# A change to a kernel

A Trainium2 kernel in raw Bass. Each change is traced through the code before it is run; then its result is given, and at the end why.

## The inputs

From the reference program:

~~~python
kernel_name = 'mk_xattn_ffn_d4_seqx_r8_1e4b64'
~~~

The reference program's inputs, by name, type and shape:

~~~text
x: float32 [4, 256, 256]
ctx_1024: float32 [4, 256, 128]
L0_xattn_Wq: float32 [256, 2048]
L0_xattn_Wk: float32 [128, 2048]
L0_xattn_Wv: float32 [128, 2048]
L0_xattn_Wo: float32 [2048, 256]
L0_xattn_gq: float32 [128]
L0_xattn_gk: float32 [128]
L0_ffn_w_gate: float32 [1024, 256]
L0_ffn_w_up: float32 [1024, 256]
L0_ffn_w_down: float32 [256, 1024]
L1_xattn_Wq: float32 [128, 128]
L1_xattn_bq: float32 [128]
L1_xattn_Wk: float32 [128, 128]
L1_xattn_bk: float32 [128]
L1_ffn_w_gate: float32 [1024, 256]
L1_ffn_w_up: float32 [1024, 256]
L1_ffn_w_down: float32 [256, 1024]
L2_xattn_Wq: float32 [256, 256]
L2_xattn_bq: float32 [256]
L2_xattn_Wk: float32 [128, 256]
L2_xattn_bk: float32 [256]
L2_xattn_Wv: float32 [128, 256]
L2_xattn_bv: float32 [256]
L2_xattn_Wkv_dca: float32 [128, 512]
L2_xattn_bkv_dca: float32 [512]
L2_xattn_qn_w: float32 [16]
L2_xattn_qn_b: float32 [16]
L2_xattn_kn_w: float32 [16]
L2_xattn_kn_b: float32 [16]
L2_xattn_kn_dca_w: float32 [16]
L2_xattn_kn_dca_b: float32 [16]
L2_xattn_Wo: float32 [256, 256]
L2_xattn_bo: float32 [256]
L2_ffn_lut: float32 [16]
L2_ffn_gate_idx: int32 [688, 256]
L2_ffn_up_idx: int32 [688, 256]
L2_ffn_down_idx: int32 [256, 688]
L3_xattn_in_proj_w: float32 [256, 128]
L3_xattn_conv_w: float32 [256, 1, 4]
L3_xattn_conv_b: float32 [256]
L3_xattn_x_proj_w: float32 [40, 256]
L3_xattn_dt_proj_w: float32 [256, 8]
L3_xattn_dt_proj_b: float32 [256]
L3_xattn_A_log: float32 [256, 16]
L3_xattn_D: float32 [256]
L3_ffn_SU_ug: float32 [256]
L3_ffn_SU_dp: float32 [1024]
L3_ffn_Wscale_ug: float32 [2048]
L3_ffn_Wscale_dp: float32 [256]
L3_ffn_W_up: float32 [1024, 256]
L3_ffn_W_gate: float32 [1024, 256]
L3_ffn_W_down: float32 [256, 1024]
~~~

## The kernel

This version passes the check below. Parts that the changes do not touch are left out, as marked.

~~~python
from contextlib import ExitStack
import concourse.bass as bass
from concourse import mybir
F32 = mybir.dt.float32
BF16 = mybir.dt.bfloat16
FP8 = mybir.dt.float8e4
I32 = mybir.dt.int32
U32 = mybir.dt.uint32
ALU = mybir.AluOpType
ACT = mybir.ActivationFunctionType
AX = mybir.AxisListType
P = 128
B, S, DIM, CDIM = 4, 256, 256, 128
T = B * S
NT = T // P
TPH = NT // 2
# ... lines 17 to 42 left out
def build(nc, a, out, stop=99):
    with ExitStack() as ctx:
# ... lines 45 to 48 left out
        PS = ctx.enter_context(nc.psum_tensor("PS", [P, 8, 512], F32))
# ... lines 50 to 223 left out
        ln_mv, ln_rstd, ln_xn, xn_free, ln_T, xnT_done = (
            sem(n) for n in ("ln_mv", "ln_rstd", "ln_xn", "xn_free", "ln_T", "xnT_done"))
# ... lines 226 to 246 left out
        guf_mm, siluf, gated, df_mm, df_add = (sem(n) for n in ("guf_mm", "siluf", "gated", "df_mm", "df_add"))
        kv2_mm, kv2_out, v2_done, var2, dev2 = (sem(n) for n in ("kv2_mm", "kv2_out", "v2_done", "var2", "dev2"))
        stk_f, stk_h, stk_r, stk_m, stk_done, stk_tr, stk_out, shift_set, v2_set = (
            sem(n) for n in ("stk_f", "stk_h", "stk_r", "stk_m", "stk_done", "stk_tr", "stk_out", "shift_set", "v2_set"))
# ... lines 251 to 257 left out
        TRANSPOSED = [0, 1, 4, 5, 6, 7, 8, 9, 10, 11, 13, 15]
# ... lines 259 to 261 left out
        def xn_read(n):
            if n in TRANSPOSED:
                return xnT_done, TRANSPOSED.index(n) + 1
# ... lines 265 to 279 left out
        def _(sp):
# ... lines 281 to 346 left out
            sp.wait_ge(df_add, 4 * 6)
# ... lines 348 to 463 left out
        def _(act):
            def ln_out(n):
                act.wait_ge(ln_T, TRANSPOSED.index(n) + 1)
                for k in range(KD):
                    last = act.copy(xnT[:, k, half_of(n) * HALF:(half_of(n) + 1) * HALF], bank(k))
                last.then_inc(xnT_done, 1)
# ... lines 470 to 474 left out
            for n in range(2):
                ln_out(n)
# ... lines 477 to 595 left out
                    act.activation(p1[b][:, q, :], bank(b)[:, q * S:(q + 1) * S], ACT.Exp,
                                   bias=nb1[:, b, q:q + 1], accum_out=ls1[:, b, q:q + 1]).then_inc(exp1, 1)
            def x_out(hf):
                act.wait_ge(xq_tr, hf + 1)
                act.copy(xqT[hf].rearrange("p k t -> p (k t)"), bank(hf).bitcast(BF16)).then_inc(xqT_done, 1)
            def hidden_out(tt):
                act.wait_ge(hq_tr, tt + 1)
                act.copy(hqT[tt % 2].rearrange("p c t -> p (c t)"), bank(1).bitcast(BF16)).then_inc(hqT_done, 1)
            x_out(0)
            for tt in range(NT):
                for nb in range(2):
                    i = 2 * tt + nb
                    act.wait_ge(gu0_mm, i + 1)
                    if i >= 2:
                        act.wait_ge(h0_done, i - 1)
                    act.activation(sg0[nb], bank(2 + nb), ACT.Silu).then_inc(silu0, 1)
                if 1 <= tt <= B:
                    act.wait_ge(at_tr, tt)
                    act.copy(AT[:, :, tt - 1, :], bank(0).rearrange("p (k q) -> p k q", k=2)).then_inc(at_out, 1)
                if tt == 1:
                    x_out(1)
                if tt >= 2:
                    hidden_out(tt - 2)
            for tt in (NT - 2, NT - 1):
                if tt == NT - 2:
                    ln_out(4)
                hidden_out(tt)
            ln_out(5)
            def heads_out2(b):
                act.wait_ge(co_tr, b + 1)
                act.copy(coT, bank(1).rearrange("p (k q) -> p k q", k=2)).then_inc(coT_done, 1)
            def deviations(j, n):
                act.wait_ge(var2, j + 1)
                act.activation(r2[:, 0:n, :], m2[:, 0:n, :], ACT.Sqrt).then_inc(dev2, 1)
            def keys_high(b):
                act.wait_ge(stk_f, b + 1)
                if b:
                    act.wait_ge(stk_tr, 4 * b)
                for at in (slice(0, 4, 3), slice(5, 6)):
                    n = 2 if at.step else 1
                    last = act.copy(kparts[:, :, at, :], kf2.unsqueeze(2).to_broadcast([P, 2 * H2, n, HD2]))
                last.then_inc(stk_h, 1)
            def keys_step(i):
                b = i // 4
                if i % 4 == 2 and b < B:
                    deviations(b, 3)
                if i % 4 == 3 and b < B:
                    keys_high(b)
                if i % 4 == 0 and b:
                    b -= 1
                    act.wait_ge(stk_r, b + 1)
                    act.copy(kparts[:, :, 1:5:3, :], ks2.unsqueeze(2).to_broadcast([P, 2 * H2, 2, HD2])).then_inc(stk_m, 1)
                if i % 4 in (1, 2) and b:
                    for c in range(2):
                        stack_out(b - 1, 2 * (i % 4 - 1) + c)
            def stack_out(j, c):
                b = j % B
                act.wait_ge(stk_tr, 4 * j + c + 1)
                src = bank(c % 2).bitcast(BF16)[0:STK, :].rearrange("p (h t) -> p h t", h=HPB)
                heads = slice(HPB * c, HPB * c + HPB)
                act.copy(ksT[:, heads, b * S:(b + 1) * S] if j < B else qsT[b % 2][:, heads, :], src).then_inc(stk_out, 1)
            def gate3(hf):
                act.wait_ge(ln_xn, 13 + 2 * hf)
                act.activation(sx, xn[:, :, :], ACT.Silu).then_inc(sx_done, 1)
            def ffn(f):
                for hf in range(2):
                    if f == 2:
                        for k in range(KD):
                            act.wait_ge(xh_mm, 2 * hf + k + 1)
                            act.activation(xhT[:, k, :], bank(k), ACT.Copy, scale=1.0 / DIM ** 0.5).then_inc(xh_out, 1)
                        if hf == 0:
                            gate3(1)
                    for c in range(FCH[f]):
                        i = CB[2 * f + hf] + c
                        rows = min(P, INTER2 - c * P) if f == 1 else P
                        act.wait_ge(guf_mm, i + 1)
                        if i >= 2:
                            act.wait_ge(gated, i - 1)
                        gain = ws3[:, FC + c:FC + c + 1] if f == 2 else 1.0
                        act.activation(sgf[i % 2][0:rows, :], bank(2 + i % 2)[0:rows, :], ACT.Silu, scale=gain).then_inc(siluf, 1)
                        if f == 0 and i == 0:
# ... lines 677 to 691 stand in the diff
            ffn(0)
            def stack_parts(b):
                j = B + b
                act.wait_ge(stk_f, B + b // 2 + 1)
                if b >= 2:
                    act.wait_ge(stk_tr, 4 * (j - 1))
                parts = stk[b % 2].rearrange("p t h (s d) -> p (t h) s d", s=6)
                wide = lambda v, n: v[:, 2 * b:2 * b + 2].rearrange("p t h d -> p (t h) d").unsqueeze(2).to_broadcast([P, 2 * H2, n, HD2])
                act.copy(parts[:, :, 0:3, :], wide(qf, 3)).then_inc(stk_h, 1)
                act.wait_ge(stk_r, j + 1)
                act.copy(parts[:, :, 3:5, :], wide(qs, 2)).then_inc(stk_m, 1)
            def maxima_out(b):
                act.wait_ge(mx_tr, b + 1)
                act.copy(mxT[b % 2], bank(0).bitcast(BF16)[0:STK, 0:S]).then_inc(mxT_done, 1)
            def lut_leaves(i, k):
                act.wait_ge(lut_bits, i + 1)
                used = 7 * i + (0, 0, 1, 3)[k]
                if used:
                    act.wait_ge(lut_pick, used)
                to = (w2[:, i * LP:(i + 1) * LP], lutC, lutD, lutC)[k]
                for dst, leaf in ((to, 2 * k), (lut_alt[k % 2], 2 * k + 1)):
                    last = act.activation(dst, lut_b0, ACT.Identity, scale=lutd[:, leaf:leaf + 1], bias=lut[:, 2 * leaf:2 * leaf + 1])
                last.then_inc(lut_leaf, 1)
            act.wait_ge(df_mm, 2 * TPH)
            stack_parts(0)
            for c in range(4):
                stack_out(B, c)
            stack_parts(1)
            maxima_out(0)
            for b in range(B):
                for h in range(H2):
                    i = b * H2 + h
                    act.wait_ge(st_mm, i + 1)
                    if i >= 3:
                        act.wait_ge(o2_mm, i - 2)
                    act.activation(pT2[i % 3].rearrange("p k q -> p (k q)"), bank(4 + i % 2), ACT.Exp,
                                   scale=float(HD2) ** -0.5).then_inc(exp2, 1)
                    piece, step = divmod(i - LUT_START, LUT_STEPS)
                    if piece >= 0 and 1 <= step <= 4:
                        lut_leaves(piece, step - 1)
                    if h < 4 and b + 1 < B:
                        stack_out(B + b + 1, h)
                    if b == 0 and h == LNT9:
                        ln_out(9)
                    if b == 0 and h == QNORM + 2:
                        deviations(B + 1, TPH)
                    if b + 2 < B and h == SPLIT2[b]:
                        stack_parts(b + 2)
                    if h == COT2 and b:
                        heads_out2(b - 1)
                    if h == SHIFT2 and b + 1 < B:
                        maxima_out(b + 1)
            act.wait_ge(lut_pick, 7 * LUT_PIECES)
            ln_out(10)
            ffn(1)
            ln_out(13)
            ffn(2)
        @block.vector
        def _(dve):
            chain = [0]
            base = [0]
            def link(ins):
                chain[0] += 1
                ins.then_inc(dvc, 1)
                dve.wait_ge(dvc, base[0] + chain[0])
            def layer_norm(n):
                layer_norm_stats(n)
                layer_norm_apply(n)
            def layer_norm_stats(n):
                t0 = TPH * half_of(n)
                for t in range(TPH):
                    last = dve.bn_stats(stats[:, t, :], X[:, t0 + t, :])
                link(last)
                for t in range(TPH):
                    last = dve.bn_aggr(mv[:, t, :], stats[:, t, :])
                last.then_inc(ln_mv, 1)
            def layer_norm_apply(n):
                t0 = TPH * half_of(n)
                dve.wait_ge(ln_rstd, n + 1)
                if n:
# ... lines 772 to 781 left out
            for n in range(2):
                layer_norm(n)
# ... lines 784 to 963 left out
            layer_norm(2)
# ... lines 965 to 1040 left out
            layer_norm(5)
# ... lines 1042 to 1044 left out
            layer_norm(6)
# ... lines 1046 to 1065 left out
            def queries(hf, part):
                half = slice(TPH * hf, TPH * hf + TPH)
                dst, heads = qf[:, half], rows_of(qf[:, half])
                if part == 0:
                    for i in range(2):
                        dve.wait_ge(q2_mm, 2 * hf + i + 1)
                        last = dve.tensor_tensor(dst[:, 2 * i:2 * i + 2].rearrange("p t h d -> p t (h d)"),
                                                 bank(i).rearrange("p (t n) -> p t n", t=2),
                                                 bq2.unsqueeze(1).to_broadcast([P, 2, DIM]), ALU.add)
                    last.then_inc(q2_out, 1)
                    dve.wait_ge(q2_out, hf + 1)
                    link(center(dst, m2[:, 0:TPH, :], TPH))
                elif part == 1:
                    variance(dst, qs[:, half], TPH)
                else:
                    dve.wait_ge(dev2, B + hf + 1)
                    over_deviation(dst, TPH)
                    link(dve.tensor_tensor(heads, heads, gain(0, TPH), ALU.mult))
                    dve.tensor_tensor(heads, heads, gain(1, TPH), ALU.add).then_inc(stk_f, 1)
# ... lines 1085 to 1089 left out
            def down_weights3(i):
                if i == 0:
                    dve.wait_ge(ld_f3, 16 * 5)
                    dve.wait_ge(ld_3, 48)
                    for k in range(KD):
                        dve.tensor_scalar(hs3[k], had, su_ug[:, k:k + 1], None, ALU.mult)
                    dve.tensor_scalar(hs3[2], had, su_ug[:, 1:2], -1.0, ALU.mult, ALU.mult).then_inc(hs3_done, 1)
                    link(dve.tensor_scalar(su_dp[:, :], su_dp[:, :], 1.0 / FF ** 0.5, None, ALU.mult))
                dve.wait_ge(hw_mm, i + 1)
                for c in (2 * i, 2 * i + 1):
                    last = dve.scalar_tensor_tensor(wf_d[:, c, :], bank(i % 2)[:, (c % 2) * DIM:(c % 2 + 1) * DIM], su_dp[:, c:c + 1],
                                                    wsd, ALU.mult, ALU.mult)
                last.then_inc(wd3_done, 1)
            def keys_step(i):
                b = i // 4
                if i % 4 == 0 and b < B:
                    if b:
                        dve.wait_ge(stk_r, b)
                    for j in range(3):
                        dve.wait_ge(kv2_mm, 3 * b + j + 1)
                        src, bias = bank((0, 1, 6)[j]), bkv2 if j < 2 else bdca2
                        split = "p (h s d) -> p s h d" if j < 2 else "p (s h d) -> p s h d"
                        src, bias = (w.rearrange(split, s=2, h=H2) for w in (src, bias))
                        v = V2[:, 2 * b + min(j, 1), :, 0 if j < 2 else HD2 + 1:HD2 if j < 2 else VW - 1]
                        dve.tensor_tensor(kf[:, j], src[:, 0], bias[:, 0], ALU.add)
                        ins = dve.tensor_tensor(v, src[:, 1], bias[:, 1], ALU.add)
                        ins.then_inc(kv2_out, 1)
                        if j:
                            dve.wait_ge(kv2_out, 3 * b + j + 1)
                            dve.tensor_scalar(v, v, mask[:, j - 1:j], None, ALU.mult).then_inc(v2_done, 1)
                if i % 4 == 0 and b:
                    dve.wait_ge(stk_m, b)
                    dve.tensor_tensor(kparts[:, :, 2, :], ks2, kparts[:, :, 1, :], ALU.subtract).then_inc(stk_done, 1)
                if i % 4 == 1:
                    dve.wait_ge(kv2_out, 3 * b + 3)
                    if b:
                        dve.wait_ge(stk_done, b)
                    link(center(kf, m2[:, 0:3, :], 3))
                    variance(kf, ks, 3)
                elif i % 4 == 2:
                    dve.wait_ge(dev2, b + 1)
                    over_deviation(kf, 3)
                    extra = kf[:, 2]
                    dve.tensor_tensor(kf2, kf2, gain(2, 2), ALU.mult)
                    link(dve.tensor_tensor(extra, extra, gain(4, 1), ALU.mult))
                    dve.tensor_tensor(kf2, kf2, gain(3, 2), ALU.add)
                    link(dve.tensor_tensor(extra, extra, gain(5, 1), ALU.add))
                    link(dve.tensor_scalar(extra, extra, mask[:, 1:2], None, ALU.mult))
                    dve.scalar_tensor_tensor(kf[:, 1], kf[:, 1], mask[:, 0:1], extra, ALU.mult, ALU.add).then_inc(stk_f, 1)
                elif i % 4 == 3:
                    dve.wait_ge(stk_h, b + 1)
                    dve.tensor_tensor(ks2, kf2, kparts[:, :, 0, :], ALU.subtract).then_inc(stk_r, 1)
            def scan_out(hf):
                dve.wait_ge(y_done, NST + 3)
                dve.wait_ge(sx_done, hf + 1)
                if hf:
                    dve.wait_ge(z_tr, TPH)
                for b in range(2):
                    last = dve.tensor_tensor(z3[:, 2 * b:2 * b + 2, :], y3[:, :, 2 * hf + b, :], sx[:, 2 * b:2 * b + 2, :], ALU.mult)
                last.then_inc(z_done, 1)
            def scan_add(b):
                for td in (2 * b, 2 * b + 1):
                    dve.wait_ge(z_tr, td + 1)
                    dve.tensor_tensor(X[:, td, :], X[:, td, :], bank(6 + td % 2)[:, 0:DIM], ALU.add).then_inc(z_add, 1)
                dve.wait_ge(z_add, 2 * b + 2)
            def ffn(f):
                for hf in range(2):
                    m = 2 * f + hf
                    for c in range(FCH[f]):
                        i = CB[m] + c
                        rows = min(P, INTER2 - c * P) if f == 1 else P
                        dve.wait_ge(siluf, i + 1)
                        if f == 2:
                            ins = dve.scalar_tensor_tensor(hT[:, c, :], bank(4 + i % 2), ws3[:, c:c + 1], sgf[i % 2], ALU.mult, ALU.mult)
                        else:
                            ins = dve.tensor_tensor(hT[0:rows, c, :], sgf[i % 2][0:rows, :], bank(4 + i % 2)[0:rows, :], ALU.mult)
                        ins.then_inc(gated, 1)
                        if f == 0:
                            if i == 0:
                                for td in range(TPH, NT):
# ... lines 1170 to 1178 stand in the diff
                            if c == 0:
                                dve.wait_ge(df_add, TPH * m)
                                layer_norm_stats(12)
                            if 1 <= c <= 4:
                                down_weights3(c - 1)
                            if c == 2:
                                layer_norm_apply(12)
                            if c == 3:
                                scan_out(0)
                            if c >= 4:
                                scan_add(c - 4)
                            if c == 5:
                                layer_norm_stats(13)
                        if f == 2 and hf == 0:
                            if c == 0:
                                scan_out(1)
# ... lines 1195 to 1201 stand in the diff
                        dve.wait_ge(wo2_add, B)
                    if not hf:
                        layer_norm(LN_FFN[f][1])
                    elif f == 1:
                        layer_norm_apply(13)
                    for t in range(TPH):
                        td = TPH * m + t
# ... lines 1209 to 1216 stand in the diff
                parts = stk[b % 2].rearrange("p t h (s d) -> p (t h) s d", s=6)
                dve.wait_ge(stk_h, B + b + 1)
                dve.tensor_tensor(r, f, parts[:, :, 0, :], ALU.subtract).then_inc(stk_r, 1)
                dve.wait_ge(stk_m, B + b + 1)
                dve.tensor_tensor(parts[:, :, 5, :], r, parts[:, :, 3, :], ALU.subtract).then_inc(stk_done, 1)
            def maxima(b, h):
                i = b * H2 + h
                sc = bank(2 + h % 2).rearrange("p (q k) -> p q k", q=2)
                dve.wait_ge(s2_mm, i + 1)
                dve.tensor_reduce(mxf[:, :, h, 0], sc[:, :, 0:MAIN], AX.X, ALU.max)
                dve.tensor_reduce(mxf[:, :, h, 1], sc[:, :, MAIN:], AX.X, ALU.max).then_inc(max2, 1)
            def maxima_parts(b):
                dve.wait_ge(max2, (b + 1) * H2)
                if b:
                    dve.wait_ge(mx_tr, b)
                link(dve.tensor_copy(mxs[:, :, 0], mxf[:, :, :, :]))
                link(dve.tensor_tensor(mxr[:, :, :, :], mxf[:, :, :, :], mxs[:, :, 0], ALU.subtract))
                link(dve.tensor_copy(mxs[:, :, 1], mxr[:, :, :, :]))
                dve.tensor_tensor(mxs[:, :, 2], mxr[:, :, :, :], mxs[:, :, 1], ALU.subtract).then_inc(mxs_done, 1)
            def normalise(b, g):
                dve.wait_ge(o2_mm, b * H2 + HPB * g + HPB)
                if b and g == 0:
                    dve.wait_ge(co_tr, b)
                o = bank(6 + g % 2)[:, 0:2 * HPB * VW].rearrange("p (h q w) -> p q h w", q=2, h=HPB)
                link(dve.reciprocal(rl2[:, :, :], bank(6 + g % 2)[:, HD2:2 * HPB * VW:HD2 + 1].rearrange("p (h s) -> p h s", s=2)))
                rl = rl2[:, :, :].rearrange("p (h q) s -> p q h s", q=2)
                to = co[:, :, HPB * g:HPB * g + HPB, :]
                wide = [P, 2, HPB, HD2]
                dve.tensor_tensor(to, o[:, :, :, 0:HD2], rl[:, :, :, 0:1].to_broadcast(wide), ALU.mult)
                link(dve.tensor_tensor(co2, o[:, :, :, HD2 + 1:VW - 1], rl[:, :, :, 1:2].to_broadcast(wide), ALU.mult))
                dve.tensor_tensor(to, to, co2, ALU.add).then_inc(o2_norm, 1)
            dve.wait_ge(ld_i2, 16 * 5)
            lp = lut[:, :].rearrange("p (k two) -> p k two", two=2)
            dve.tensor_tensor(lutd[:, :], lp[:, :, 1], lp[:, :, 0], ALU.subtract)
            def lut_bit_masks(i):
                piece = w2[:, i * LP:(i + 1) * LP].bitcast(I32)
                for m, bit in zip(lut_m, (2, 4, 8)):
                    dve.tensor_scalar(m, piece, bit, None, ALU.bitwise_and)
                alt = lut_alt[0].bitcast(I32)
                link(dve.tensor_scalar(alt, piece, 1, None, ALU.bitwise_and))
                dve.tensor_copy(lut_b0, alt).then_inc(lut_bits, 1)
            def lut_step(i, step):
                A = w2[:, i * LP:(i + 1) * LP]
                m1, m2, m3 = (m.bitcast(U32) for m in lut_m)
                def choose(to, m, other):
                    dve.copy_predicated(to, m, other).then_inc(lut_pick, 1)
                n = 7 * i
                if step == 0:
                    if i:
                        dve.wait_ge(lut_pick, n)
                    else:
                        dve.wait_ge(q2_mm, 4)
                    lut_bit_masks(i)
                elif 2 <= step <= 5:
                    k = step - 2
                    dve.wait_ge(lut_leaf, 4 * i + k + 1)
                    choose((A, lutC, lutD, lutC)[k], m1, lut_alt[k % 2])
                    if k % 2:
                        dve.wait_ge(lut_pick, n + (2, 5)[k // 2])
                        choose((A, lutD)[k // 2], m2, lutC)
                elif step == 6:
                    dve.wait_ge(lut_pick, n + 6)
                    choose(A, m3, lutD)
            stack_rest(0)
            stack_rest(1)
            for h in range(H2):
                maxima(0, h)
            maxima_parts(0)
            for b in range(B):
                for h in range(H2):
                    i = b * H2 + h
                    if b + 1 < B:
                        for hn in first_pass(b, h):
                            maxima(b + 1, hn)
                        if h == SHIFT2 - 1:
                            maxima_parts(b + 1)
                    if b == 0 and h == LN9:
                        dve.wait_ge(df_add, TPH * 2)
                        layer_norm(9)
                    if b == 0 and 0 <= h - QNORM < 3:
                        queries(1, h - QNORM)
# ... lines 1298 to 1306 left out
                    if b == B - 1 and h == WO2 + 2:
                        dve.wait_ge(wo2_add, 2)
                        layer_norm(10)
            normalise(B - 1, H2 // HPB - 1)
            ffn(1)
            dve.wait_ge(df_add, TPH * 4)
            layer_norm(14)
            ffn(2)
        @block.tensor
        def _(pe):
# ... lines 1317 to 1322 left out
            def ln_transpose(n):
                pe.wait_ge(ln_xn, n + 1)
                if n:
                    pe.wait_ge(xnT_done, TRANSPOSED.index(n))
                for k in range(KD):
                    for t in range(TPH):
                        last = pe.transpose(bank(k)[:, t * P:(t + 1) * P], xn[:, t, k * P:(k + 1) * P], ident[:, :])
                last.then_inc(ln_T, 1)
            for n in range(2):
                ln_transpose(n)
# ... lines 1333 to 1432 left out
            pe.wait_ge(xnT_done, 2)
# ... lines 1434 to 1539 left out
                    i = 2 * tt + nb
                    if i >= 2:
                        pe.wait_ge(h0_done, i - 1)
                    for w, to in ((wgT0, 2 + nb), (wuT0, 4 + nb)):
                        for k in range(KD):
                            last = pe.matmul(bank(to), xqT[tt // TPH][:, k, (tt % TPH) * P:(tt % TPH + 1) * P],
                                             w[:, k, nb * 512:(nb + 1) * 512], start=k == 0, stop=k == KD - 1)
                    last.then_inc(gu0_mm, 1)
            def attention1_transpose(b):
                pe.wait_ge(pn1, b + 1)
                if b:
                    pe.wait_ge(at_out, b)
                for k in range(2):
                    for q in range(2):
                        last = pe.transpose(bank(0)[:, k * S + q * P:k * S + (q + 1) * P], p1[b][:, q, k * P:(k + 1) * P], ident[:, :])
                last.then_inc(at_tr, 1)
            def hidden_transpose(tt):
                pe.wait_ge(deq_done, QH[tt] + 1)
                if tt:
                    pe.wait_ge(hqT_done, tt)
                else:
                    pe.wait_ge(xqT_done, 2)
                if tt == NT - 2:
                    pe.wait_ge(xnT_done, 3)
                for c in range(FC):
                    last = pe.transpose(bank(1).bitcast(BF16)[:, c * P:(c + 1) * P], hq[tt % 2][:, c * P:(c + 1) * P], identb[:, :])
                last.then_inc(hq_tr, 1)
            def ffn0_down(tt):
                pe.wait_ge(hqT_done, tt + 1)
                if tt >= 2:
                    pe.wait_ge(d0_add, tt - 1)
                for c in range(FC):
                    last = pe.matmul(bank(6 + tt % 2)[:, 0:DIM], hqT[tt % 2][:, c, :], wdT0[:, c, :], start=c == 0, stop=c == FC - 1)
                last.then_inc(d0_mm, 1)
            pe.wait_ge(w_add, G)
            pe.wait_ge(ssm_use, 4 * NST + 1)
            x_transpose(0)
            pe.wait_ge(exp1, 2 * B)
            for tt in range(NT):
                ffn0_gate_up(tt)
                if tt == 1:
                    x_transpose(1)
                if 1 <= tt <= B:
                    attention1_transpose(tt - 1)
                if tt >= 3:
                    ffn0_down(tt - 3)
                if tt >= 2:
                    hidden_transpose(tt - 2)
            def attend1(hf):
                pe.wait_ge(xnT_done, TRANSPOSED.index(4 + 2 * hf) + 1)
                for t in range(TPH):
                    td = TPH * hf + t
                    if td >= 2:
                        pe.wait_ge(x1_add, td - 1)
                    for k in range(KD):
                        last = pe.matmul(bank(6 + td % 2)[:, 0:DIM], xnT[:, k, td * P:(td + 1) * P], AT[:, k, td // 2, :],
                                         start=k == 0, stop=k == KD - 1)
                    last.then_inc(x1_mm, 1)
            ffn0_down(NT - 3)
            pe.wait_ge(at_out, B)
            ln_transpose(4)
            hidden_transpose(NT - 2)
            pe.wait_ge(d0_add, NT - 2)
            attend1(0)
            pe.wait_ge(x1_add, TPH)
            ffn0_down(NT - 2)
            hidden_transpose(NT - 1)
            ffn0_down(NT - 1)
            def stack_transpose(j, c):
                pe.wait_ge(stk_done, j + 1)
                k = 4 * j + c
                if k >= 2:
                    pe.wait_ge(stk_out, k - 1)
                for h in range(HPB):
                    for t in range(2):
                        last = pe.transpose(bank(c % 2).bitcast(BF16)[0:STK, h * S + t * P:h * S + (t + 1) * P],
                                            (kstk if j < B else stk[j % 2])[:, t, HPB * c + h, :], identb[:, :])
                last.then_inc(stk_tr, 1)
            def keys_values(b):
                if b:
                    pe.wait_ge(kv2_out, 3 * b)
                if b >= 2:
                    pe.wait_ge(stk_out, 4 * (b - 1))
                for j in range(3):
                    t = 2 * b + min(j, 1)
                    pe.matmul(bank((0, 1, 6)[j]), ctxT[:, t * P:(t + 1) * P], wkv2 if j < 2 else wdca2,
                              start=True, stop=True).then_inc(kv2_mm, 1)
            def keys_step(i):
                b = i // 4
                if i % 4 in (1, 2) and b:
                    if i % 4 == 1 and b < B:
                        pe.wait_ge(kv2_out, 3 * b + 3)
                    for c in range(2):
                        stack_transpose(b - 1, 2 * (i % 4 - 1) + c)
            def queries(hf):
                pe.wait_ge(xnT_done, TRANSPOSED.index(8 + hf) + 1)
                for i in range(2):
                    for t in range(2):
                        td = TPH * hf + 2 * i + t
                        for k in range(KD):
                            last = pe.matmul(bank(i)[:, t * DIM:(t + 1) * DIM], xnT[:, k, td * P:(td + 1) * P],
                                             wq2[:, k, :], start=k == 0, stop=k == KD - 1)
                    last.then_inc(q2_mm, 1)
            def heads_transpose2(b):
                pe.wait_ge(o2_norm, HPB * (b + 1))
                for k in range(2):
                    for q in range(2):
                        last = pe.transpose(bank(1)[:, k * S + q * P:k * S + (q + 1) * P],
                                            co[:, q, 8 * k:8 * k + 8, :].rearrange("p h d -> p (h d)"), ident[:, :])
                last.then_inc(co_tr, 1)
            def output2(b):
                pe.wait_ge(coT_done, b + 1)
                for t in range(2):
                    for k in range(KD):
                        last = pe.matmul(bank(0)[:, t * DIM:(t + 1) * DIM], coT[:, k, t * P:(t + 1) * P], wo2[:, k, :],
                                         start=k == 0, stop=k == KD - 1)
                last.then_inc(wo2_mm, 1)
            def down_weights3(i):
                if i == 0:
                    pe.wait_ge(bf_done, 14)
                if i >= 2:
                    pe.wait_ge(wd3_done, i - 1)
                pe.matmul(bank(i % 2), had, bf[1][:, 2 * i:2 * i + 2, :].rearrange("p c n -> p (c n)"),
                          start=True, stop=True).then_inc(hw_mm, 1)
            def scan_transpose(b):
                pe.wait_ge(z_done, b // 2 + 1)
                pe.wait_ge(df_add, TPH * (3 + b // 2))
                for lc in range(2):
                    td = 2 * b + lc
                    if td >= 2:
                        pe.wait_ge(z_add, td - 1)
                    for c in range(2):
                        last = pe.transpose(bank(6 + lc)[:, c * P:(c + 1) * P], z3[:, 2 * (b % 2) + c, lc * P:(lc + 1) * P], ident[:, :])
                    last.then_inc(z_tr, 1)
            def ffn(f, ld, wg, wu, wd, nch):
                hid = INTER2 if f == 1 else FF
                for hf in range(2):
                    m = 2 * f + hf
                    src = xnT[:, :, hf * HALF:(hf + 1) * HALF]
                    pe.wait_ge(xnT_done, TRANSPOSED.index(LN_FFN[f][hf]) + 1)
                    if f == 2:
                        for k in range(KD):
                            pe.matmul(bank(k), hs3[0], src[:, 0, :], start=True, stop=False)
                            pe.matmul(bank(k), hs3[1 + k], src[:, 1, :], start=False, stop=True).then_inc(xh_mm, 1)
                        pe.wait_ge(xh_out, 2 * hf + 2)
                        src = xhT
                    for c in range(nch):
                        i = CB[m] + c
                        rows = min(P, hid - c * P)
                        if f == 0 and i % 4 == 0 and i:
                            if i == 2 * B:
                                pe.wait_ge(df_add, TPH)
                            keys_values(i // 4)
                        if i >= 2:
                            pe.wait_ge(gated, i - 1)
                        for w, to in ((wg, 2 + i % 2), (wu, 4 + i % 2)):
                            for k in range(KD):
                                last = pe.matmul(bank(to)[0:rows, :], w[:, k, c * P:c * P + rows], src[:, k, :],
                                                 start=k == 0, stop=k == KD - 1)
                        last.then_inc(guf_mm, 1)
                        if f == 0 and i == 0:
                            ln_transpose(6)
                        if f == 0 and i == 1:
                            pe.wait_ge(d0_add, NT)
                            attend1(1)
                            pe.wait_ge(x1_add, NT)
# ... lines 1706 to 1711 stand in the diff
                            output2(B - 1)
                        if f == 1 and hf and 1 <= c <= 4:
                            down_weights3(c - 1)
                        if f == 1 and hf and c >= 4:
                            scan_transpose(c - 4)
                        if f == 2 and hf == 0 and 1 <= c <= 2:
                            scan_transpose(c + 1)
                    if f == 1 and hf or f == 2 and not hf:
# ... lines 1720 to 1728 stand in the diff
                            pe.wait_ge(df_add, td - 1)
                        if t == TPH - 1 and not hf:
                            if f == 0:
                                pe.wait_ge(stk_out, 4)
                            if f == 1:
                                pe.wait_ge(wo2_add, B)
                            ln_transpose(LN_FFN[f][1])
                        if t == TPH - 1 and f == 1 and hf:
                            pe.wait_ge(wd3_done, 4)
                            ln_transpose(13)
                        for c in range(nch):
                            rows = min(P, hid - c * P)
                            if t == 0:
                                pe.wait_ge(gated, CB[m] + c + 1)
# ... lines 1743 to 1751 stand in the diff
            ln_transpose(5)
            pe.wait_ge(ld_f1, 48)
            pe.wait_ge(ld_2, 16 * 13)
            ffn(0, ld_f1, wf_g, wf_u, wf_d, FC)
            def scores(b, h):
                i = b * H2 + h
                pe.wait_ge(stk_out, 4 * (B + b) + h // HPB + 1)
                if i >= 2:
                    pe.wait_ge(max2, i - 1)
                for q in range(2):
                    last = pe.matmul(bank(2 + h % 2)[:, q * S:(q + 1) * S], qsT[b % 2][:, h, q * P:(q + 1) * P],
                                     ksT[:, h, b * S:(b + 1) * S], start=True, stop=True)
                last.then_inc(s2_mm, 1)
            def maxima(b):
                pe.wait_ge(mxs_done, b + 1)
                for q in range(2):
                    last = pe.transpose(bank(0).bitcast(BF16)[0:STK, q * P:(q + 1) * P],
                                        mxs[:, q].rearrange("p s h w -> p (s h w)"), identb[:, :])
                last.then_inc(mx_tr, 1)
            def shifted(b, h):
                i = b * H2 + h
                if h == 0:
                    pe.wait_ge(mxT_done, b + 1)
                if i >= 2:
                    pe.wait_ge(exp2, i - 1)
                for k in range(2):
                    to = bank(4 + i % 2)[:, k * S:(k + 1) * S]
                    pe.matmul(to, ksT[:, h, (2 * b + k) * P:(2 * b + k + 1) * P], qsT[b % 2][:, h, :], start=True, stop=False)
                    last = pe.matmul(to, shiftw[:, h, k * P:(k + 1) * P], mxT[b % 2], start=False, stop=True)
                last.then_inc(st_mm, 1)
            def values(i):
                b, h = i // H2, i % H2
                g = i // HPB
                pe.wait_ge(exp2, i + 1)
                if h % HPB == 0 and g >= 2:
                    pe.wait_ge(o2_norm, g - 1)
                for q in range(2):
                    at = (2 * (h % HPB) + q) * VW
                    for k in range(2):
                        v = ((2 * b + k) * H2 + h) * VW
                        last = pe.matmul(bank(6 + g % 2)[:, at:at + P], pT2[i % 3][:, k, q * P:(q + 1) * P],
                                         V2flat[:, v:v + P], start=k == 0, stop=k == 1)
                last.then_inc(o2_mm, 1)
            pe.wait_ge(stk_out, 4 * B)
            for c in range(4):
                stack_transpose(B, c)
            for h in range(H2):
                scores(0, h)
            pe.wait_ge(stk_out, 4 * B + 4)
            maxima(0)
            pe.wait_ge(shift_set, 1)
            for b in range(B):
                for h in range(H2):
                    i = b * H2 + h
                    shifted(b, h)
                    if b + 1 < B:
                        if h < 4:
                            if h < 2:
                                pe.wait_ge(mxT_done, b + 1)
                            stack_transpose(B + b + 1, h)
                        for hn in first_pass(b, h):
                            scores(b + 1, hn)
                        if h == SHIFT2:
                            if b:
                                pe.wait_ge(wo2_add, b)
                            else:
                                pe.wait_ge(q2_out, 2)
                            maxima(b + 1)
                    if b == 0 and h == LNT9:
                        pe.wait_ge(stk_out, 4 * (B + 2))
                        ln_transpose(9)
                    if b == 0 and h == QPROJ:
                        queries(1)
                    if h == COT2 and b:
                        pe.wait_ge(stk_out, 4 * min(B + b + 2, 2 * B))
                        heads_transpose2(b - 1)
                    if h == WO2 and b:
                        output2(b - 1)
                    if i:
                        values(i - 1)
            values(STEPS2 - 1)
            pe.wait_ge(wo2_add, B - 1)
            ln_transpose(10)
# ... lines 1835 to 1919 left out
~~~

## The check

Each version is built for the chip and then run in the instruction-level simulator with its race detector on. The run must end, and the outputs must be finite and agree with the reference within bounds. A version can fail by a data race, a semaphore race, a deadlock, NaN or inf, wrong values, a read of memory that it has not written, or a refusal by the build. The simulator fills memory that was never written with NaN and refuses most reads of bytes that still belong to an earlier tile.

## Change 1, to the kernel above

~~~diff
--- before.py
+++ after.py
@@ -677,15 +677,16 @@
                             ln_out(6)
                         if f == 0:
                             keys_step(i)
+                        if f == 0 and i == 3 * B - 1:
+                            ln_out(8)
                         if f == 1 and hf == 0 and c == 0:
                             heads_out2(B - 1)
                         if f == 1 and hf and c == 2:
                             gate3(0)
                     if f == 0 and hf:
                         keys_step(4 * B)
-                        ln_out(8)
+                        deviations(B, TPH)
                         keys_step(4 * B + 1)
-                        deviations(B, TPH)
                         keys_step(4 * B + 2)
                     if not hf:
                         ln_out(LN_FFN[f][1])
@@ -1170,9 +1171,6 @@
                                     attend1_add(td)
                                 ones_of_odd_tiles()
                             keys_step(i)
-                            if i == 11:
-                                dve.wait_ge(df_add, TPH)
-                                layer_norm(8)
                         if f == 1 and hf == 0 and c == 2:
                             output2(B - 1)
                         if f == 1 and hf:
@@ -1195,7 +1193,9 @@
                             if 1 <= c <= 2:
                                 scan_add(c + 1)
                     if f == 0 and hf:
+                        queries(0, 0)
                         keys_step(4 * B)
+                        queries(0, 1)
                     if f == 0 and hf == 0:
                         dve.wait_ge(x1_add, NT)
                     if f == 1 and hf == 0:
@@ -1209,8 +1209,11 @@
                         dve.wait_ge(df_mm, td + 1)
                         tile = TPH * hf + t
                         dve.tensor_tensor(X[:, tile, :], X[:, tile, :], bank(6 + td % 2)[:, 0:DIM], ALU.add).then_inc(df_add, 1)
-                        if f == 0 and hf and t < 3:
-                            queries(0, t)
+                        if f == 0 and hf and t == 0:
+                            queries(0, 2)
+                    if f == 0 and not hf:
+                        dve.wait_ge(df_add, TPH)
+                        layer_norm(8)
             ffn(0)
             def stack_rest(b):
                 f, r = (rows_of(v[:, 2 * b:2 * b + 2]) for v in (qf, qs))
@@ -1706,6 +1709,12 @@
                             keys_values(0)
                         if f == 0:
                             keys_step(i)
+                        if f == 0 and i == 3 * B - 1:
+                            pe.wait_ge(stk_out, 8)
+                            ln_transpose(8)
+                        if f == 0 and i == 4 * B - 1:
+                            pe.wait_ge(stk_out, 12)
+                            queries(0)
                         if f == 1 and hf == 0 and c == 0:
                             heads_transpose2(B - 1)
                         if f == 1 and hf == 0 and c == 1:
@@ -1720,9 +1729,6 @@
                         pe.wait_ge(z_add, TPH * f)
                     if f == 0:
                         pe.wait_ge(kv2_out, 6 * hf + 6)
-                        if hf:
-                            pe.wait_ge(stk_out, 12)
-                            ln_transpose(8)
                     for t in range(TPH):
                         td = TPH * m + t
                         if td >= 2:
@@ -1743,9 +1749,6 @@
                             last = pe.matmul(bank(6 + td % 2)[:, 0:DIM], hT[0:rows, c, t * P:(t + 1) * P], wd[0:rows, c, :],
                                              start=c == 0, stop=c == nch - 1)
                         last.then_inc(df_mm, 1)
-                        if f == 0 and hf and t == 0:
-                            pe.wait_ge(xnT_done, TRANSPOSED.index(8) + 1)
-                            queries(0)
                         if f == 0 and hf and 1 <= t <= 2:
                             pe.wait_ge(q2_out, 1)
                             keys_step(4 * B + t)
~~~

### Trace

1. The diff, hunk by hunk.
 - Scalar queue, chunk loop: `ln_out(8)` now runs at `i == 3 * B - 1`, which is 11 (ln_T, xnT_done, banks 0 and 1, xnT). `deviations(B, TPH)` now precedes `keys_step(4 * B + 1)` (var2, dev2, m2, r2).
 - Vector queue: `layer_norm(8)` leaves i = 11 together with its `df_add` wait.
 - Vector queue: `queries(0, 0)` and `queries(0, 1)` now surround `keys_step(4 * B)` (q2_mm, banks 0 and 1, qf, m2, qs).
 - Vector queue: `queries(0, 2)` runs after the add of t = 0. `layer_norm(8)` goes to the end of half 0, with `df_add >= TPH`.
 - Tensor queue: `ln_transpose(8)` runs at i = 11 behind `stk_out >= 8`. `queries(0)` runs at i = 15 behind `stk_out >= 12`.
 - Tensor queue: the old transpose before the down loop goes, with its `stk_out >= 12`.
 - Tensor queue: the old `queries(0)` after t = 0 goes, with its duplicate `xnT_done` wait (the function itself holds the same wait).

2. Sizes. The key steps run for i = 0..15 and `keys_step(4 * B)` follows, so f = 0 has 8 chunks per half, `CB[1]` is 8, and half 1 covers i = 8..15. B = 4 and KD = 2 (DIM 256 over 128). `TRANSPOSED.index(8)` is 6, so `ln_out(8)` waits for `ln_T >= 7` and brings `xnT_done` to 7.

3. Can layer norm 8 run at its new place? In half 0 the vector queue does the four adds (df_add 1..4), waits for `df_add >= TPH`, and only then reads X tiles 0..3. That is ordered. `layer_norm_apply` waits for `ln_rstd >= 9`; who raises it, and the free-slot lines 772 to 781, are left out. Normalisation 7 is consumed by `ln_transpose(LN_FFN[f][1])` at t = 3 of the half-0 down loop, and the scalar queue runs the matching `ln_out` right after its half-0 loop, before i = 8. No printed wait forms a cycle here.

4. Does the new transpose at i = 11 overwrite data still being read from banks 0 and 1? Previous users are `keys_values(2)` at i = 8 and `stack_transpose(1, c)` at i = 9, 10. The tensor queue at i = 9 waits `kv2_out >= 9`, so the vector reads of batch 2 are over. The scalar `stack_out(0, ·)` calls at i = 5, 6 give stk_out 4 and `stack_out(1, ·)` at i = 9, 10 give 8. The new line `pe.wait_ge(stk_out, 8)` closes this entry side.

5. Does the new `ln_out(8)` overwrite a live xnT half? Assuming tiles 0..3, as `queries(0)` reads for td 0..3, it writes half 0. The readers are the gate and up matmuls of i = 0..7, issued before `ln_transpose(8)` on the tensor queue. The Trainium skill's TensorE page says matmuls start and complete in program order, and `act.wait_ge(ln_T, 7)` follows that transpose. The write is ordered.

6. Now the exit side of the same transpose. After `ln_transpose(8)`, banks 0 and 1 hold data until the two scalar copies `act.copy(xnT[:, k, ...], bank(k))` finish, signalled by xnT_done = 7. What does the tensor queue touch next? The i = 11 iteration is over. At i = 12, `if f == 0 and i % 4 == 0 and i:` is true, and `i == 2 * B` is false (8, not 12), so no df_add wait. `keys_values(3)` is called at once, ahead of the `gated` wait and the gate/up matmuls of that chunk.

7. The waits in `keys_values(3)` are `kv2_out >= 9` and `stk_out >= 4 * (3 - 1) = 8`. The first was already met at i = 9, the second is the very value that the new line demanded before the transpose. Both are true on arrival. Then `pe.matmul(bank((0, 1, 6)[j]), ...)` with j = 0 writes bank 0, and j = 1 writes bank 1, both on all partitions. Nothing waits for `xnT_done >= 7`.

8. Could some other wait order them indirectly? `ln_transpose(8)` itself waits only for `xnT_done >= 6`, the previous one. The last `gated` wait on the tensor queue is at i = 11, for 10; that concerns chunk 9, before `ln_out(8)`. The scalar copies need ln_T = 7, raised only by the last transpose, so they cannot precede it. Before them the scalar queue also has Silu of chunk 11 and `keys_high(2)`, which waits `stk_f >= 3` and performs two copies. So the reads may begin well after the matmuls of `keys_values(3)`. Later, `queries(0)` at i = 15 does wait for `xnT_done >= 7`, but that comes three chunks too late for the matmuls at i = 12.

9. This is a scalar read and a tensor write of the same bytes of banks 0 and 1, unordered. The skill's PSUM page calls a tensor write against a scalar read in one bank and quadrant a collision, and says software must guard it with a semaphore. In the former order the transpose stood after chunk 15, where no `keys_values` followed; its next bank-0 use was `queries(0)` behind `xnT_done >= 7`. The move loses that property.

10. Remaining places. `queries(0)` at i = 15: banks 0 and 1 were last read by vector for batch 3, covered by `kv2_out >= 12` at i = 13, and by `stack_out(2, ·)` at i = 13, 14, covered by `stk_out >= 12`. Vector `queries(0, 0)` waits `q2_mm >= 2`; neither count depends on later vector work, so no cycle shows.

11. The scalar `deviations(4, 4)` waits `var2 >= 5`, which `queries(0, 1)` should raise through `variance`, whose body is left out. That follows `keys_step(16)`, which needs `stk_m >= 4`, and the scalar `keys_step(16)` comes before the deviations. The order agrees. m2 was last read by deviations 3, and vector waited `dev2 >= 4` at i = 14. `stack_transpose(3, ·)` at t = 1, 2 still stands behind `q2_out >= 1`, so the query banks are drained.

12. Weighing: no hang appears in the printed lines, and every wait at i = 11 and 12 can be met. The fault met first should be the unordered pair in banks 0 and 1: `keys_values(3)` against the copies of `ln_out(8)`. It exists on every schedule as a missing edge, and wrong queries would only be its consequence. The forecast is a data race.

Verdict before the run: it fails with a data race (chance of passing: 4 in 100).

### Result

The version failed with a data race.

~~~text
PsumBankConflict: PSUM bank conflict (core 0): Activation READ(PS) and the earlier PE WRITE(PS) both use PSUM bank 0, partitions 0-31, and nothing orders them: the earlier instruction is PE instruction #1806 and engine Activation is only synchronized with PE instructions through #1805.
Prior Instruction I-5240 :  PE Matmult wait:S[stk_out]>=8 out=[dt.float32@PS_set:[[4096, 128], [1, 512]]] in=[dt.float32@regC_set:[[6144, 128], [1, 512]], dt.float32@ctxT_set+768:[[1024, 128], [1, 128]]] start_tensor_calc=True stop_tensor_calc=True tile_size=(128, 128) tile_position=(0, 0)  update:S[kv2_mm]++1
Current Instruction I-993 : ACT TensorCopy wait:S[ln_T]>=7 out=[dt.float32@xnT_set:[[2048, 128], [1, 512]]] in=[dt.float32@PS_set:[[4096, 128], [1, 512]]] 
~~~

## Trying a fix

Steps 6 to 9 found this fault. The prior PE Matmult, with `stk_out` >= 8 and `kv2_mm`++1, is the j = 0 write of `keys_values(3)`; the Activation read of bank 0 into `xnT`, with `ln_T` >= 7, is `ln_out(8)`. The missing edge is `xnT_done` >= 7.

~~~diff
--- before.py
+++ after.py
@@ -1693,4 +1693,6 @@
                             if i == 2 * B:
                                 pe.wait_ge(df_add, TPH)
+                            if i == 3 * B:
+                                pe.wait_ge(xnT_done, TRANSPOSED.index(8) + 1)
                             keys_values(i // 4)
                         if i >= 2:
~~~

At i = 12 the tensor queue now waits for both copies of `ln_out(8)`, so banks 0 and 1 are free for j = 0 and 1. The scalar queue reaches those copies with `guf_mm` >= 12, `stk_f` >= 3, `stk_tr` >= 8 and `ln_T` >= 7, all raised without chunk 12, so no cycle appears. Remaining risk lies after i = 12: earlier query writes to `qf`, `qs` and `m2`, whose storage and helper bodies are left out. Chance of passing: 85 in 100.

The patched version passed the check.

The run confirms that the `xnT_done` edge was the missing one and that no second fault shows in the simulator; the patched version was not run on a chip. It cures the fault. It gives up an overlap: at i = 12 the bank 6 matmul and the gate and up matmuls also wait for both copies. The same wait would fit inside `keys_values`, for b = 3. The doubts over left-out storage and helper bodies caused no failure.

## Why change 1 failed

The deciding rule is the message's bank conflict: a write and a read by two engines in one PSUM bank and one group of 32 partitions need an order. The Trainium skill's PSUM page agrees, and on a chip the results could be spoiled, by a collision or by key data copied into `xnT`. Before the change, `keys_values(3)` preceded the transpose, and the next writer of banks 0 and 1, `queries(0)`, waited for the copies.

The trace in hindsight. The forecast was right. Step 7 decided it: both waits of `keys_values(3)` are true on arrival, and neither names `xnT_done`. Step 8 also gave the order that the run shows, the tensor write first and the scalar read later.

Steps 3, 5 and 11 rest partly on left-out lines: who raises `ln_rstd`, the halves behind `LN_FFN` and `half_of`, and the body of `variance`. The patched version keeps the moved `layer_norm(8)` and the order of `queries` and `deviations`, so in the simulator no fault came of those doubts. The trace named no second fault, and the run of the patched version showed none.

To carry over. When a transpose into shared PSUM banks moves on the tensor queue, find the next write to those banks after the new place, and check that it is ordered after the copy that empties them, by a wait for that copy's semaphore or through other waits, and not only after earlier users.
